# Rebalancing the tanh additions between ScalarE and VectorE in the later quarters, with new places for ScalarE's softmax, gate and router steps

A Trainium2 kernel in raw Bass, reviewed for correctness before it was run.

## The reference

~~~python
import numpy as np
import jax
import jax.numpy as jnp
def _softmax(x, axis=-1):
    return jax.nn.softmax(x, axis=axis)
def _gelu(x):
    return jax.nn.gelu(x, approximate=True)
def _silu(x):
    return jax.nn.silu(x)
def _sigmoid(x):
    return jax.nn.sigmoid(x)
def _layernorm(x, axis=-1, eps=1e-05):
    m = jnp.mean(x, axis=axis, keepdims=True)
    v = jnp.var(x, axis=axis, keepdims=True)
    return (x - m) / jnp.sqrt(v + eps)
def _scatter_add(tgt, idx, src, axis=0):
    return tgt.at[idx].add(src)
def _segment_sum(src, seg, n):
    return jax.ops.segment_sum(src, seg, n)
kernel_name = 'mk_flamingo_gated_d1_seqx_r4_8d9d30'
def setup_inputs(seed: int=0):
    np.random.seed(seed)
    _w = jnp.asarray
    def _rec_inputs():
        import jax
        import jax.numpy as jnp
        _rk = jax.random.key(seed)
        x = -0.0005207 + 1.001 * jax.random.normal(jax.random.fold_in(_rk, 1), (2, 1024, 256), jnp.float32)
        _lenS = 1024 - jax.random.randint(jax.random.fold_in(_rk, 7), (2,), 0, max(1, 1024 // 4) + 1, jnp.int32)
        _lenS2 = 77 - jax.random.randint(jax.random.fold_in(_rk, 8), (2,), 0, max(1, 77 // 4) + 1, jnp.int32)
        _ctx_1024P = jax.random.normal(jax.random.fold_in(_rk, 12), (2, 16, 256), jnp.float32)
        _ctx_1024c = jax.random.dirichlet(jax.random.fold_in(_rk, 512), 0.3 * jnp.ones((16,), jnp.float32), (2, 77))
        _ctx_1024t = jnp.einsum('bsk,bkd->bsd', _ctx_1024c, _ctx_1024P)
        _ctx_1024t = _ctx_1024t * jax.lax.rsqrt(jnp.mean(jnp.square(_ctx_1024t)) + 1e-12) * 0.953939
        ctx_1024 = 0.00191187 + 0.999416 * (_ctx_1024t + 0.3 * jax.random.normal(jax.random.fold_in(_rk, 612), (2, 77, 256), jnp.float32))
        _validS = jnp.arange(1024)[None, :] < _lenS[:, None]
        _validS2 = jnp.arange(77)[None, :] < _lenS2[:, None]
        _causal = jnp.tril(jnp.ones((1024, 1024), dtype=bool))
        mask_BxS_ff1 = jnp.where(jnp.ones((2, 1024), dtype=bool), 1.0, 0.0).astype(jnp.float32)
        mask_BxS2_ik0 = jnp.where(jnp.broadcast_to(_validS2[:, :], (2, 77)), 0, 1).astype(jnp.int32)
        _g = jax.random.normal(jax.random.fold_in(_rk, 9001), (2, 1), jnp.float32)
        _g = jnp.sign(_g) * jnp.maximum(jnp.abs(_g), 1.0) + (_g == 0) * 1.0
        g_xattn = _g[0]
        g_ffn = _g[1]
        return (x, ctx_1024, mask_BxS_ff1, mask_BxS2_ik0, g_xattn, g_ffn)
    x, ctx_1024, mask_BxS_ff1, mask_BxS2_ik0, g_xattn, g_ffn = _rec_inputs()
    def _L0_xattn_setup():
        import jax, jax.numpy as jnp
        import numpy as np
        B, F, T, D = (8, 64, 32, 256)
        NEG = -1e+30
        key = jax.random.key(seed)
        ks = jax.random.split(key, 10)
        s = 1.0 / np.sqrt(D)
        return {'features': jax.random.normal(ks[0], (B, F, D), jnp.float32), 'masks': jnp.ones((B, F), jnp.float32), 'textual_features': jax.random.normal(ks[1], (B, T, D), jnp.float32), 'q_masks': jax.random.randint(ks[2], (B, T), 0, 2, jnp.int32), 'Ws': jax.random.normal(ks[3], (D, D), jnp.float32) * s, 'W': jax.random.normal(ks[4], (D, D), jnp.float32) * s, 'w': jax.random.normal(ks[5], (D, 1), jnp.float32) * s, 'b': jax.random.normal(ks[6], (1, D), jnp.float32) * s, 'Wcw': jax.random.normal(ks[7], (1, D), jnp.float32) * s, 'bcw': jnp.zeros((1,), jnp.float32), 'Wcb': jax.random.normal(ks[8], (1, D), jnp.float32) * s, 'bcb': jnp.zeros((1,), jnp.float32)}
    _L0_xattn_all = _L0_xattn_setup()
    _L0_xattn_in = {k: v for k, v in _L0_xattn_all.items() if k in ('Ws', 'W', 'w', 'b', 'Wcw', 'bcw', 'Wcb', 'bcb')}
    del _L0_xattn_all
    def _L0_ffn_setup():
        import jax, jax.numpy as jnp
        import numpy as np
        B, S, D, E, K = (4, 512, 256, 8, 2)
        H = 4 * D
        key = jax.random.key(seed)
        k0, k1, k2, k3 = jax.random.split(key, 4)
        x = jax.random.normal(k0, (B, S, D), dtype=jnp.float32)
        router_w = jax.random.normal(k1, (E, D), dtype=jnp.float32) * 0.02
        w1 = jax.random.normal(k2, (E, H, D), dtype=jnp.float32) * 0.02
        w2 = jax.random.normal(k3, (E, D, H), dtype=jnp.float32) * 0.02
        return {'x': x, 'router_w': router_w, 'w1': w1, 'w2': w2}
    _L0_ffn_all = _L0_ffn_setup()
    _L0_ffn_in = {k: v for k, v in _L0_ffn_all.items() if k in ('router_w', 'w1', 'w2')}
    del _L0_ffn_all
    return {'x': x, 'ctx_1024': ctx_1024, 'mask_BxS_ff1': mask_BxS_ff1, 'mask_BxS2_ik0': mask_BxS2_ik0, 'g_xattn': g_xattn, 'g_ffn': g_ffn, 'L0_xattn_Ws': _L0_xattn_in['Ws'], 'L0_xattn_W': _L0_xattn_in['W'], 'L0_xattn_w': _L0_xattn_in['w'], 'L0_xattn_b': _L0_xattn_in['b'], 'L0_xattn_Wcw': _L0_xattn_in['Wcw'], 'L0_xattn_bcw': _L0_xattn_in['bcw'], 'L0_xattn_Wcb': _L0_xattn_in['Wcb'], 'L0_xattn_bcb': _L0_xattn_in['bcb'], 'L0_ffn_router_w': _L0_ffn_in['router_w'], 'L0_ffn_w1': _L0_ffn_in['w1'], 'L0_ffn_w2': _L0_ffn_in['w2']}
def reference(x, ctx_1024, mask_BxS_ff1, mask_BxS2_ik0, g_xattn, g_ffn, L0_xattn_Ws, L0_xattn_W, L0_xattn_w, L0_xattn_b, L0_xattn_Wcw, L0_xattn_bcw, L0_xattn_Wcb, L0_xattn_bcb, L0_ffn_router_w, L0_ffn_w1, L0_ffn_w2):
    import jax
    import jax.numpy as jnp
    def _L0_xattn_ref(features, masks, textual_features, q_masks, Ws, W, w, b, Wcw, bcw, Wcb, bcb):
        import jax, jax.numpy as jnp
        import numpy as np
        B, F, T, D = (8, 64, 32, 256)
        NEG = -1e+30
        txt_proj = jnp.einsum('btd,de->bte', textual_features, Ws)
        feat_proj = jnp.einsum('bfd,de->bfe', features, W)
        h = jnp.tanh(txt_proj[:, None, :, :] + feat_proj[:, :, None, :] + b[None, None, :, :][..., 0, :])
        rho = jnp.einsum('bftd,d->bft', h, w[:, 0])
        qm = q_masks.astype(jnp.float32)
        rho = rho + (1.0 - qm)[:, None, :] * NEG
        att = jax.nn.softmax(rho, axis=-1)
        txt_h = jnp.einsum('bft,btd->bfd', att, textual_features)
        w_s = jnp.tanh(jnp.einsum('bfd,od->bfo', txt_h, Wcw) + bcw)
        b_s = jnp.tanh(jnp.einsum('bfd,od->bfo', txt_h, Wcb) + bcb)
        return w_s * features + b_s
    def _L0_ffn_ref(x, router_w, w1, w2):
        import jax, jax.numpy as jnp
        import numpy as np
        B, S, D, E, K = (4, 512, 256, 8, 2)
        H = 4 * D
        b, s, d = x.shape
        e = router_w.shape[0]
        logits = jnp.einsum('bsd,ed->bse', x, router_w)
        probs = jax.nn.softmax(logits, axis=-1)
        topk_vals, topk_idx = jax.lax.top_k(probs, K)
        x_flat = x.reshape(b * s, d)
        vals = topk_vals.reshape(b * s, K)
        idx = topk_idx.reshape(b * s, K)
        out = jnp.zeros_like(x_flat)
        for eid in range(e):
            w = jnp.sum(jnp.where(idx == eid, vals, jnp.zeros((), x.dtype)), axis=-1)
            h = jax.nn.gelu(x_flat @ w1[eid].T, approximate=False)
            y = h @ w2[eid].T
            out = out + w[:, None] * y
        return out.reshape(b, s, d)
    x = x + jnp.tanh(g_xattn[0]) * _L0_xattn_ref(_layernorm(x, axis=-1), mask_BxS_ff1, ctx_1024, mask_BxS2_ik0, L0_xattn_Ws, L0_xattn_W, L0_xattn_w, L0_xattn_b, L0_xattn_Wcw, L0_xattn_bcw, L0_xattn_Wcb, L0_xattn_bcb)
    x = x + jnp.tanh(g_ffn[0]) * _L0_ffn_ref(_layernorm(x, axis=-1), L0_ffn_router_w, L0_ffn_w1, L0_ffn_w2)
    return x
_drawn_inputs = setup_inputs
def setup_inputs(seed=0):
    import zlib
    import numpy as np
    out = dict(_drawn_inputs(seed))
    spreads = {}
    factors = {'L0_xattn_b': 8.0, 'L0_ffn_router_w': 2.678}
    for name, (base, spread) in spreads.items():
        noise = np.random.default_rng([zlib.crc32(name.encode()), seed]).standard_normal(out[name].shape)
        drawn = base * np.exp(spread * noise) if base else spread * noise
        out[name] = jnp.asarray(drawn.astype(out[name].dtype))
    for name, factor in factors.items():
        out[name] = (out[name] * factor).astype(out[name].dtype)
    return out
~~~

## The kernel before

This version passed the check below.

Parts that the change does not touch are left out, as marked.

~~~python
from contextlib import ExitStack
import concourse.bass as bass
from concourse import mybir
ALU = mybir.AluOpType
ACT = mybir.ActivationFunctionType
AX = mybir.AxisListType
F32 = mybir.dt.float32
I32 = mybir.dt.int32
U32 = mybir.dt.uint32
P = 128
B, S, D, T = 2, 1024, 256, 77
E, H = 8, 1024
DC, HC = D // P, H // P
NTOK = B * S
QT = 512
NQ, TPQ = NTOK // QT, QT // P
CG = 4
RS = -(-T // CG)
TP = RS * CG
NBLK = RS * DC
HB = 4
NEG = 1e30
FILL = -3e38
EPS = 1e-5
TABLES = (5, 6, 6)
BASE = (0, 5, 11, 17)
SURE = 17
def worst_case():
    lost = {0}
    for n, q, base in zip(TABLES, (1, 2, 3), BASE):
        after = set()
        for w in lost:
            left = 2 * QT * q - P * base + w
            for f in range(max(0, -(-(left - E * (P - 1)) // P)), left // P + 1):
# ... lines 35 to 37 left out
                elif q == len(TABLES):
                    raise AssertionError("a partial tile in the last early table")
                else:
                    least = -(-short * (left - P * f) // E)
                    after |= set(range(w, w + max(0, P * short - least) + 1))
        lost = after
    return SURE + max((2 * NTOK - P * SURE + w + E * (P - 1)) // P for w in lost)
NT = worst_case()
NT_LAST = NT - SURE
TABLES = TABLES + (NT_LAST,)
CAP = NTOK + P
PADROW = E * CAP
NROWS = PADROW + P
META = 1 + E
ROW = D + META
P_LINKS = 1
FIRST_Q, FIRST_K = 1, 22
def in_register(eng, value):
    return value if isinstance(value, int) else eng.to_reg(value)
class Link:
    def __init__(self, eng, sem, base):
        self.eng, self.sem, self.base, self.n = eng, sem, base, 0
    def __call__(self, ins, first=None):
        self.n += 1
        ins.then_inc(self.sem, 1)
        value = self.base + self.n
        if first:
            value = in_register(self.eng, value)
            self.eng.wait_ge(*first)
        self.eng.wait_ge(self.sem, value)
def flamingo_moe(nc, x, ctxT, mask, columns, scalars, Ws, W, router, w1, w2, out):
    with ExitStack() as ctx:
        def sb(name, shape, dt=F32):
            return ctx.enter_context(nc.sbuf_tensor(name, shape, dt))
        def sem(name):
            return ctx.enter_context(nc.semaphore(name))
        w1_st = sb("w1_st", [P, 2, DC, H])
        w2_sb = sb("w2_sb", [P, E, HC, D])
        featT = sb("featT", [P, DC, NQ, QT])
        hbuf = sb("hbuf", [P, HB, CG, QT])
        x_res = sb("x_res", [P, TPQ, D])
        x2T = sb("x2T", [P, DC, QT])
        rows = sb("rows", [P, TPQ, ROW])
        W_sb = sb("W_sb", [P, DC, D])
        sc = sb("sc", [P, TPQ, TP])
        tmp = sb("tmp", [P, 2, TPQ, TP])
        rhoT = tmp[:].rearrange("p a t c -> p (a t c)")[:, 0:QT]
        ident = sb("ident", [P, P])
        before = sb("before", [P, P])
        ones = sb("ones", [P, P])
        wpad = sb("wpad", [P, DC, 64])
        txtb = sb("txtb", [P, DC, B, TP])
        cwb = sb("cwb", [P, B, 2, TP])
        mneg = sb("mneg", [P, B, TP])
        cols = sb("cols", [P, 4, DC])
        rT = sb("rT", [P, DC, E])
        gs = sb("gs", [P, 4])
        tg = sb("tg", [P, 2])
        negh = sb("negh", [P, TPQ])
        stats = sb("stats", [P, TPQ, 6])
        mv = sb("mv", [P, NTOK // P, 2])
        var = sb("var", [P, TPQ])
        rstd = sb("rstd", [P, NTOK // P])
        stats2 = sb("stats2", [P, TPQ, 6])
        mv2 = sb("mv2", [P, TPQ, 2])
        var2 = sb("var2", [P, TPQ])
        rstd2 = sb("rstd2", [P, TPQ])
        mx = sb("mx", [P, TPQ])
        den = sb("den", [P, TPQ])
        ws = sb("ws", [P, 2, TPQ])
        wt = sb("wt", [P, 2, TPQ])
        ab = sb("ab", [P, 3, TPQ])
        lg = sb("lg", [P, TPQ, E])
        top = sb("top", [P, TPQ, E])
        topi = sb("topi", [P, TPQ, E], U32)
        topf = sb("topf", [P, TPQ, 2])
        pick = sb("pick", [P, 3, TPQ, E])
        dl = sb("dl", [P, TPQ, E])
        zs = sb("zs", [P, TPQ])
        cum = sb("cum", [P, TPQ + 1, E])
        pos = sb("pos", [P, TPQ, E])
        sel = tmp[:].rearrange("p a t c -> p (a t c)")[:, 0:2 * TPQ * E].rearrange(
            "p (a t e) -> p a t e", a=2, t=TPQ)
        slotf = sb("slotf", [P, 2, TPQ])
        slot = sb("slot", [P, 2, TPQ], I32)
        region = sb("region", [P, E])
        tokid = sb("tokid", [P, NTOK // P], I32)
        iota8 = sb("iota8", [P, E])
        iotan = sb("iotan", [P, NT_LAST])
        iota16 = sb("iota16", [P, 2 * E])
        left = sb("left", [P, E])
        full_i = sb("full_i", [P, E], I32)
        full = sb("full", [P, E])
        key = sb("key", [P, E])
        beats = sb("beats", [P, E, E])
        first = sb("first", [P, 2 * E])
        end = sb("end", [P, 2 * E])
        length = sb("length", [P, 2 * E])
        taken = sb("taken", [P, 2 * E])
        grain = sb("grain", [P, 2 * E])
        start = sb("start", [P, E])
        shift = sb("shift", [P, E])
        place_at = sb("place_at", [P, 2 * E])
        worked = sb("worked", [P, E])
        owns = sb("owns", [P, 2, NT_LAST, 2 * E])
        what = sb("what", [P, 2, NT_LAST, 2 * E])
        tabf = sb("tabf", [P, 2, NT_LAST])
        tab_e = sb("tab_e", [P, NT], I32)
        tab_r = sb("tab_r", [P, NT], I32)
        tab_o = sb("tab_o", [P, NT, E])
        pad_r = sb("pad_r", [P, E], I32)
        pad = sb("pad", [P, ROW])
        xs = sb("xs", [P, 2, ROW])
        xsT = sb("xsT", [P, DC, P])
        meta = sb("meta", [P, 4, 2])
        gates = sb("gates", [P, 2, E])
        hgT = sb("hgT", [P, 2, HC, P])
        y_sb = sb("y_sb", [P, 2, D])
        xp = hgT[:, 1].rearrange("p c d -> p (c d)").rearrange("p (t d) -> p t d", t=TPQ)
        xnT = hgT[:, 0].rearrange("p c d -> p (c d)").rearrange("p (c k) -> p c k", c=DC)
        Ws_sb = x2T[:].rearrange("p c k -> p (c k)")[:, 0:DC * D].rearrange("p (c d) -> p c d", c=DC)
        ctx_sb = x2T[:].rearrange("p c k -> p (c k)")[:, DC * D:DC * (D + B * TP)].rearrange("p (c t) -> p c t", c=DC)
        wrep = x_res[:].rearrange("p t d -> p (t d)")[:, 0:2 * DC * P].rearrange("p (k c m) -> p k c m", k=2, c=DC)
        mask_i = sc[:, 0:B, :].bitcast(I32)
        xn = rows[:, :, 0:D]
        scratch = nc.dram_tensor("row_scratch", [NROWS, ROW], F32, kind="Internal").ap()
        def bank(name, n=1):
            return ctx.enter_context(nc.psum_tensor(name, [P, n * 512], F32))
        rho = [bank("rho0"), bank("rho1")]
        misc = [bank("misc0"), bank("misc1")]
        h_ps = bank("h_ps", 2)
        xsT_bank = bank("xsT_bank")
        y_bank = bank("y_bank")
        y_ps = y_bank[:, 0:D]
        xsT_ps = xsT_bank[:, 0:D]
        consts_in = sem("consts_in")
        x_in = sem("x_in")
        text_in = sem("text_in")
        W_in = sem("W_in")
        w_in = sem("w_in")
        fill_in = sem("fill_in")
        pads_in = sem("pads_in")
        pool_const = sem("pool_const")
        dve_const = sem("dve_const")
        gate_t = sem("gate_t")
        setup_ps = sem("setup_ps")
        setup_sb = sem("setup_sb")
        p_link = sem("p_link")
        mv_ok = sem("mv_ok")
        s_link = sem("s_link")
        r_link = sem("r_link")
        padrow_ok = sem("padrow_ok")
        var1_ok = sem("var1_ok")
        rstd1_ok = sem("rstd1_ok")
        xn_ok = sem("xn_ok")
        xnT_ps_ok = sem("xnT_ps_ok")
        xnT_sb_ok = sem("xnT_sb_ok")
        feat_ps_ok = sem("feat_ps_ok")
        feat_sb_ok = sem("feat_sb_ok")
        sum_ok = sem("sum_ok")
        h_ok = sem("h_ok")
        h_used = sem("h_used")
        rhoT_ok = sem("rhoT_ok")
        rho_ps_ok = sem("rho_ps_ok")
        shifted_ok = sem("shifted_ok")
        exp_ok = sem("exp_ok")
        ws_ok = sem("ws_ok")
        wt_ok = sem("wt_ok")
        xres_in = sem("xres_in")
        x1_ok = sem("x1_ok")
        x1_out = sem("x1_out")
        rstd2_ok = sem("rstd2_ok")
        x2_ok = sem("x2_ok")
        x2T_ps_ok = sem("x2T_ps_ok")
        x2T_sb_ok = sem("x2T_sb_ok")
        lg_ps_ok = sem("lg_ps_ok")
        pick_ok = sem("pick_ok")
        rexp_ok = sem("rexp_ok")
        count_ps_ok = sem("count_ps_ok")
        rows_ok = sem("rows_ok")
        scattered = sem("scattered")
        table_ok = sem("table_ok")
        xs_in = [sem("xs_in0"), sem("xs_in1")]
        w1_in = [sem("w1_in0"), sem("w1_in1")]
        xsT_ps_ok = sem("xsT_ps_ok")
        xsT_ok = sem("xsT_ok")
        h_ps_ok = sem("h_ps_ok")
        hg_ok = sem("hg_ok")
        meta_ok = sem("meta_ok")
        y_ps_ok = sem("y_ps_ok")
        y_ok = sem("y_ok")
        added = sem("added")
        N_CONST = 4
        POOL_CONSTS = 11
        DVE_CONSTS = 5
        x_rows = x.rearrange("b s d -> (b s) d").rearrange("(t p) d -> p t d", p=P)
        out_rows = out.rearrange("(t p) d -> p t d", p=P)
        PE_P = {13 * k + d: (k + 1, s) for k in range(NQ - 1)
                for d, s in ((1, "turn"), (4, "project0"), (6, "project1"))}
        DVE_P = {13 * k + d: (k + 1, s) for k in range(NQ - 1)
                 for d, s in ((0, "stats"), (3, "norm"), (6, "turned"), (9, "projected0"), (11, "projected1"))}
        PE_S = {4: "turn_x2", 5: "logits", 7: "count"}
        ACT_S = {(1, 2): "exp", (2, 3): "tanh", (8, 1): "exp_router"}
        DVE_S = {3: ("scores_out",), 4: ("mask",), 5: ("gates",), 6: ("x1", "stats"), 8: ("x2",), 9: ("x2T",),
                 10: ("top2",), 11: ("place",), 14: ("ranks",), 16: ("table",)}
        UP = tuple(62 + 8 * i for i in range(5)) + tuple(106 + 8 * i for i in range(7))
        EARLY = len(UP)
        TURN = (59,) + tuple(u + 3 for u in UP[:4]) + tuple(u - 5 for u in UP[5:]) + (UP[-1] + 3,)
        DOWN = tuple(u + 12 for u in UP[:4]) + (102,) + tuple(u + 12 for u in UP[5:])
        GELU = tuple(u + 6 for u in UP)
        XOUT = tuple(t + 5 for t in TURN)
        YOUT = tuple(d + 7 for d in DOWN)
        LAST = NQ * NBLK
        PE_TILE = {}
        for name, places in (("up0", UP), ("up1", tuple(u + 2 for u in UP)), ("turn", TURN),
                             ("down0", DOWN), ("down1", tuple(d + 2 for d in DOWN))):
            for i, g in enumerate(places):
                if g < LAST:
                    PE_TILE.setdefault(g, []).append((name, i))
        ACT_TILE = {g: i for i, g in enumerate(GELU) if g < LAST}
        DVE_TILE = {}
        for name, places in (("x", XOUT), ("y", YOUT)):
            for i, g in enumerate(places):
                if g < LAST:
                    DVE_TILE.setdefault(g, []).append((name, i))
        assert sum(len(v) for v in PE_TILE.values()) == 5 * EARLY + 1 - 3
        assert len(ACT_TILE) == EARLY - 1 and sum(len(v) for v in DVE_TILE.values()) == 2 * EARLY + 1 - 3
        DIRECT0 = range(0, NBLK, 3)
        def summed(q, k):
            n = CG if k // DC < RS - 1 else T - CG * (RS - 1)
            if q == 0:
                return n, n - (1 if n == CG and k in DIRECT0 else 0)
            return n, n - (3 if k < 7 else 1 if k < 13 else 0)
        QUADS = (NT - 1 - (SURE + 1)) // 4
        LOOP_END = SURE + 1 + 4 * QUADS
        block = ctx.enter_context(nc.Block())
        @block.sync
        def _(sp):
            sp.dma_start(xp, x_rows[:, 0:TPQ, :]).then_inc(x_in, 16)
            sp.dma_start(Ws_sb, Ws.rearrange("(c p) e -> p c e", p=P)).then_inc(text_in, 16)
            sp.dma_start(ctx_sb.rearrange("p c (b t) -> p (c b) t", b=B)[:, :, 0:T], ctxT).then_inc(text_in, 16)
            sp.dma_start(cols[:], columns).then_inc(consts_in, 16)
            sp.dma_start(W_sb[:], W.rearrange("(c p) e -> p c e", p=P)).then_inc(W_in, 16)
            sp.dma_start(mask_i[:, :, 0:T], mask.partition_broadcast(P)).then_inc(consts_in, 16)
            sp.dma_start(gs[:], scalars.partition_broadcast(P)).then_inc(consts_in, 16)
            sp.dma_start(rT[:], router).then_inc(consts_in, 16)
            for q in range(1, NQ):
                sp.wait_ge(xn_ok, q)
                sp.dma_start(xp, x_rows[:, TPQ * q:TPQ * (q + 1), :]).then_inc(x_in, 16)
            for e in range(E):
                sp.dma_start(w2_sb[:, e], w2[:, e]).then_inc(w_in, 16)
            sp.wait_ge(pool_const, POOL_CONSTS)
            sp.dma_start(scratch[PADROW:NROWS, :], pad[:]).then_inc(fill_in, 16)
            def res_load(q):
                if q == 0:
                    sp.wait_ge(setup_ps, 4)
                else:
                    sp.wait_ge(x1_out, 16 * q)
                    sp.wait_ge(x2_ok, q)
                sp.dma_start(x_res[:], x_rows[:, TPQ * q:TPQ * (q + 1), :]).then_inc(xres_in, 16)
            def x1_store(q):
                sp.wait_ge(x1_ok, q + 1)
                sp.dma_start(out_rows[:, TPQ * q:TPQ * (q + 1), :], x_res[:]).then_inc(x1_out, 16)
            def pads(nth):
                sp.wait_ge(padrow_ok, nth + 1)
                for e in range(E):
                    r = sp.value_load(pad_r[0:1, e:e + 1], min_val=0, max_val=NROWS - P)
                    sp.dma_start(scratch[bass.ds(r, P), :], pad[:]).then_inc(pads_in, 16)
            def settled(q, padded):
                sp.wait_ge(table_ok, q + 1)
                sp.wait_ge(pads_in, 16 * E * padded)
                sp.wait_ge(scattered, 16 * 2 * TPQ * (q + 1))
                sp.wait_ge(x1_out, 16 * (q + 1))
            def xs_load(i, par):
                if not (isinstance(i, int) and i < 2):
                    sp.wait_ge(meta_ok, 2 * i - 2)
                r = sp.value_load(tab_r[0:1, bass.ds(i, 1)], min_val=0, max_val=NROWS - P)
                sp.dma_start(xs[:, par, :], scratch[bass.ds(r, P), :]).then_inc(xs_in[par], 16)
                e = sp.value_load(tab_e[0:1, bass.ds(i, 1)], min_val=0, max_val=E - 1)
                if not (isinstance(i, int) and i < 2):
                    sp.wait_ge(hg_ok, i - 1)
                sp.dma_start(w1_st[:, par], w1[:, bass.ds(e, 1)].rearrange("p o c m -> p (o c) m")).then_inc(w1_in[par], 16)
            res_load(0)
            x1_store(0)
            res_load(1)
            pads(0)
            sp.wait_ge(fill_in, 16)
            settled(0, 1)
            for i in range(0, 5):
                xs_load(i, i % 2)
            x1_store(1)
            res_load(2)
            pads(1)
            settled(1, 2)
            for i in range(5, 9):
                xs_load(i, i % 2)
            x1_store(2)
            res_load(3)
            for i in range(9, 11):
                xs_load(i, i % 2)
            settled(2, 2)
            for i in range(11, 15):
                xs_load(i, i % 2)
            x1_store(3)
            for i in range(15, 17):
                xs_load(i, i % 2)
            pads(2)
            settled(3, 3)
            xs_load(SURE, SURE % 2)
            with sp.Fori(0, QUADS) as n:
                for u in range(1, 5):
                    xs_load(SURE + u + 4 * n, (SURE + u) % 2)
            for i in range(LOOP_END, NT):
                xs_load(i, i % 2)
        @block.gpsimd
        def _(pool):
            g = nc.gpsimd
            g.memset(negh[:], -0.5).then_inc(pool_const, 1)
            g.memset(ident[:], 0.0).then_inc(pool_const, 1)
            g.memset(ones[:], 1.0).then_inc(pool_const, 1)
            pool.wait_ge(pool_const, 3)
            g.affine_select(out=ident[:], in_=ident[:], compare_op=ALU.not_equal, fill=1.0, base=0,
                            pattern=[[-1, P]], channel_multiplier=1).then_inc(pool_const, 1)
            g.affine_select(out=before[:], in_=ones[:], compare_op=ALU.is_gt, fill=0.0, base=0,
                            pattern=[[1, P]], channel_multiplier=-1).then_inc(pool_const, 1)
            g.iota(tokid[:], pattern=[[P, NTOK // P]], base=0, channel_multiplier=1).then_inc(pool_const, 1)
            g.iota(iota8[:], pattern=[[1, E]], base=0, channel_multiplier=0,
                   allow_small_or_imprecise_dtypes=True).then_inc(pool_const, 1)
            g.iota(iotan[:], pattern=[[1, NT_LAST]], base=0, channel_multiplier=0,
                   allow_small_or_imprecise_dtypes=True).then_inc(pool_const, 1)
            g.memset(pad[:], 0.0).then_inc(pool_const, 1)
            g.iota(iota16[:], pattern=[[0, 2], [1, E]], base=0, channel_multiplier=0,
                   allow_small_or_imprecise_dtypes=True).then_inc(pool_const, 1)
            pool.wait_ge(pool_const, 9)
            g.iota(pad[:, D:D + 1].bitcast(I32), pattern=[[0, 1]], base=NTOK,
                   channel_multiplier=1).then_inc(pool_const, 1)
            pool.wait_ge(pool_const, POOL_CONSTS)
            pool.dma_start(out[NTOK:NTOK + P, :], pad[:, 0:D]).then_inc(added, 16)
            for q in range(NQ):
                pool.wait_ge(var1_ok, q + 1)
                g.tensor_tensor(rstd[:, TPQ * q:TPQ * (q + 1)], var[:], negh[:], ALU.pow).then_inc(rstd1_ok, 1)
            def root(q):
                pool.wait_ge(x1_ok, q + 1)
                g.tensor_tensor(rstd2[:], var2[:], negh[:], ALU.pow).then_inc(rstd2_ok, 1)
            def scatter(q):
                pool.wait_ge(pool_const, POOL_CONSTS)
                if q in (1, 2):
                    for i in (BASE[q] - 2, BASE[q] - 1):
                        pool.wait_ge(xs_in[i % 2], 16 * (i // 2 + 1))
                pool.wait_ge(rows_ok, q + 1)
                for t in range(TPQ):
                    for k in range(2):
                        g.indirect_dma_start(
                            out=scratch, out_offset=bass.IndirectOffsetOnAxis(ap=slot[:, k, t:t + 1], axis=0),
                            in_=rows[:, t, :], in_offset=None).then_inc(scattered, 16)
            def add(i, slot4):
                y_count, add_count = in_register(pool, i + 1), in_register(pool, 16 * (i + 1))
                pool.wait_ge(pool_const, POOL_CONSTS)
                pool.wait_ge(y_ok, y_count)
                pool.wait_ge(added, add_count)
                g.indirect_dma_start(
                    out=out, out_offset=bass.IndirectOffsetOnAxis(ap=meta[:, slot4, 0:1].bitcast(I32), axis=0),
                    in_=y_sb[:, slot4 % 2, :], in_offset=None, compute_op=ALU.add).then_inc(added, 16)
            root(0)
            scatter(0)
            root(1)
            add(0, 0)
            add(1, 1)
            scatter(1)
            for i in range(2, 5):
                add(i, i % 4)
            root(2)
            add(5, 1)
            scatter(2)
            for i in range(6, 11):
                add(i, i % 4)
            root(3)
            add(11, 3)
            add(12, 0)
            scatter(3)
            for i in range(13, SURE + 1):
                add(i, i % 4)
            with pool.Fori(0, QUADS) as n:
                for u in range(1, 5):
                    add(SURE + u + 4 * n, (SURE + u) % 4)
            for i in range(LOOP_END, NT):
                add(i, i % 4)
            pool.wait_ge(added, 16 * (NT + 1))
        @block.scalar
        def _(act):
            s = nc.scalar
            act.wait_ge(consts_in, 16 * N_CONST)
            s.activation(tg[:], gs[:, 0:2], ACT.Tanh).then_inc(gate_t, 1)
            def tanh_block(q, k, bb):
                act.wait_ge(sum_ok, NBLK * q + k + 1)
                n, m = summed(q, k)
                r, c = k // DC, k % DC
                at = 0
                if m:
                    h = hbuf[:, k % HB, 0:m, :]
                    ins = s.activation(h, h, ACT.Tanh)
                    if m == n:
                        ins.then_inc(h_ok, 1)
                    if q and (k, at) in ACT_S:
                        settle(ACT_S[k, at], q - 1)
                for j in range(m, n):
                    ins = s.activation(hbuf[:, k % HB, j, :], featT[:, c, q, :],
                                       ACT.Tanh, bias=txtb[:, c, bb, CG * r + j:CG * r + j + 1])
                    at += 1
                    if j == n - 1:
                        ins.then_inc(h_ok, 1)
                    if q and (k, at) in ACT_S:
                        settle(ACT_S[k, at], q - 1)
            def settle(step, q):
                if step == "exp":
                    act.wait_ge(shifted_ok, q + 1)
                    s.activation(sc[:], sc[:], ACT.Exp).then_inc(exp_ok, 1)
                elif step == "tanh":
                    act.wait_ge(ws_ok, q + 1)
                    s.activation(wt[:], ws[:], ACT.Tanh).then_inc(wt_ok, 1)
                elif step == "exp_router":
                    act.wait_ge(pick_ok, q + 1)
                    s.activation(dl[:], dl[:], ACT.Exp).then_inc(rexp_ok, 1)
            def gelu(i, par):
                act.wait_ge(h_ps_ok, i + 1)
                if not (isinstance(i, int) and i < 2):
                    act.wait_ge(y_ps_ok, i - 1)
                s.activation(hgT[:, par].rearrange("p c k -> p (c k)"), h_ps[:], ACT.Gelu).then_inc(hg_ok, 1)
            for q in range(NQ):
                for k in range(NBLK):
                    tanh_block(q, k, q // 2)
                    if NBLK * q + k in ACT_TILE:
                        i = ACT_TILE[NBLK * q + k]
                        gelu(i, i % 2)
            gelu(11, 1)
            settle("exp", NQ - 1)
            gelu(12, 0)
            settle("tanh", NQ - 1)
            gelu(13, 1)
            gelu(14, 0)
            settle("exp_router", NQ - 1)
            for i in range(15, SURE + 1):
                gelu(i, i % 2)
# ... lines 481 to 486 left out
        def _(pe):
# ... lines 488 to 502 left out
            def prepare(step, q):
                if step == "turn":
                    pe.wait_ge(xn_ok, q + 1)
                    for c in range(DC):
# ... lines 507 to 510 left out
                        ins.then_inc(xnT_ps_ok, 1)
                else:
                    if q == 0:
                        pe.wait_ge(W_in, 16)
# ... lines 515 to 520 left out
            def rho_block(q, k):
                r, c = k // DC, k % DC
                pe.wait_ge(h_ok, NBLK * q + k + 1)
                n = CG if r < RS - 1 else T - CG * (RS - 1)
                for j in range(n):
                    last = r == RS - 1 or (r == RS - 2 and j >= T - CG * (RS - 1))
# ... lines 527 to 584 left out
            def expert(i):
                return pe.value_load(tab_e[0:1, bass.ds(i, 1)], min_val=0, max_val=E - 1)
            def quarter(q):
                e = None
                if q:
                    settle("turn_scores", q - 1)
                for k in range(NBLK):
# ... lines 592 to 602 left out
                    for name, i in todo:
                        if name == "turn":
                            turn_x(i, i % 2, i // 2 + 1)
                        elif name in ("up0", "up1"):
                            up(i, i % 2, i // 2 + 1, int(name[-1]))
                        else:
                            down(i, i % 2, int(name[-1]), e)
            def step(i, slot4, count, following, early=lambda: None, halfway=lambda: None, late=lambda: None,
# ... lines 611 to 650 left out
        def _(dve):
# ... lines 652 to 683 left out
            def prepare(step, q):
# ... lines 685 to 702 left out
                elif step == "turned":
                    for c in range(DC):
                        dve.wait_ge(xnT_ps_ok, DC * q + c + 1)
                        v.tensor_copy(xnT[:, c, :], misc[c][:]).then_inc(xnT_sb_ok, 1)
                else:
                    e = int(step[-1])
                    dve.wait_ge(feat_ps_ok, DC * q + e + 1)
# ... lines 710 to 720 left out
            def settle(step, q, bb):
                def wide(a, n, axis=2):
                    shape = list(a.shape)
                    shape.insert(axis, n)
                    return a.unsqueeze(axis).to_broadcast(shape)
                if step == "scores_out":
                    dve.wait_ge(h_used, NBLK * (q + 1))
                    v.tensor_copy(rhoT, rho[q % 2][:]).then_inc(rhoT_ok, 1)
                elif step == "mask":
                    dve.wait_ge(rho_ps_ok, q + 1)
                    scores = misc[0][:].rearrange("p (n j r) -> p n r j", n=TPQ, j=CG)[:, :, 0:RS, :]
                    m = wide(mneg[:, bb if isinstance(bb, int) else bass.ds(bb, 1), :].rearrange(
                        "p (r j) -> p r j" if isinstance(bb, int) else "p o (r j) -> p (o r) j", j=CG), TPQ, 1)
                    link(v.tensor_tensor(sc[:].rearrange("p n (r j) -> p n r j", j=CG), scores, m, ALU.add))
                    link(v.tensor_reduce(mx[:], sc[:], AX.X, ALU.max))
                    v.tensor_tensor(sc[:], sc[:], wide(mx[:], TP), ALU.subtract).then_inc(shifted_ok, 1)
                elif step == "gates":
                    dve.wait_ge(exp_ok, q + 1)
                    v.tensor_reduce(den[:], sc[:], AX.X, ALU.add)
                    for k in range(2):
                        cw = cwb[:, bb, k, :] if isinstance(bb, int) else cwb[:, bass.ds(bb, 1), k, :].rearrange(
                            "p o t -> p (o t)")
                        ins = v.tensor_tensor(tmp[:, k], sc[:], wide(cw, TPQ, 1), ALU.mult)
# ... lines 744 to 881 left out
            def quarter(q):
                for k in range(NBLK):
# ... lines 884 to 886 left out
                    for name, i in DVE_TILE.get(NBLK * q + k, ()):
                        if name == "x":
                            x_out(i, i % 4)
                        else:
                            y_out(i, i % 4)
                    sum_block(q, k, q // 2)
# ... lines 893 to 945 left out
def kernel(**inputs):
# ... lines 947 to 950 left out
    def column(v):
        return v.reshape(DC, P).T
    laid = {
        "x": a["x"],
# ... lines 955 to 965 left out
    for name, v in laid.items():
        v = np.ascontiguousarray(v)
        arrays["in_" + name] = v
        args.append(nc.dram_tensor("in_" + name, v.shape, mybir.dt.from_np(v.dtype), kind="ExternalInput").ap())
    out = nc.dram_tensor("out_0", (NTOK + P, D), F32, kind="ExternalOutput").ap()
    flamingo_moe(nc, *args, out)
    r = run_bass_kernel_spmd(nc, [arrays], core_ids=[0])
    return r.results[0]["out_0"][:NTOK].reshape(B, S, D)
~~~

## The change

In quarters 1 to 3 the additive-attention blocks share their feature-plus-text additions between VectorE and ScalarE, where ScalarE takes a column directly through the activation's bias. The change spreads the 27 direct columns evenly, one per block for blocks 0 to 26, where they had been crowded into the first thirteen blocks. ScalarE now moves through the early blocks at a different pace. Its three steps for the previous quarter (softmax exp, gate tanh, router exp) therefore move to later blocks, close to when VectorE has their operands ready.

~~~diff
--- before.py
+++ after.py
@@ -236,9 +236,9 @@
                 for d, s in ((1, "turn"), (4, "project0"), (6, "project1"))}
         DVE_P = {13 * k + d: (k + 1, s) for k in range(NQ - 1)
                  for d, s in ((0, "stats"), (3, "norm"), (6, "turned"), (9, "projected0"), (11, "projected1"))}
         PE_S = {4: "turn_x2", 5: "logits", 7: "count"}
-        ACT_S = {(1, 2): "exp", (2, 3): "tanh", (8, 1): "exp_router"}
+        ACT_S = {(2, 0): "exp", (4, 0): "tanh", (10, 1): "exp_router"}
         DVE_S = {3: ("scores_out",), 4: ("mask",), 5: ("gates",), 6: ("x1", "stats"), 8: ("x2",), 9: ("x2T",),
                  10: ("top2",), 11: ("place",), 14: ("ranks",), 16: ("table",)}
         UP = tuple(62 + 8 * i for i in range(5)) + tuple(106 + 8 * i for i in range(7))
         EARLY = len(UP)
@@ -266,9 +266,9 @@
         def summed(q, k):
             n = CG if k // DC < RS - 1 else T - CG * (RS - 1)
             if q == 0:
                 return n, n - (1 if n == CG and k in DIRECT0 else 0)
-            return n, n - (3 if k < 7 else 1 if k < 13 else 0)
+            return n, n - (1 if k < 27 else 0)
         QUADS = (NT - 1 - (SURE + 1)) // 4
         LOOP_END = SURE + 1 + 4 * QUADS
         block = ctx.enter_context(nc.Block())
         @block.sync
~~~

## The check

The check is the build for the chip, then a run in the instruction-level simulator with its race detector on. The run must end, and the outputs must be finite and agree with the reference within bounds. The ways it can end:

A. it passes
B. a data race: two accesses to the same memory (SBUF, PSUM or DRAM) that nothing orders, a PSUM bank conflict among them
C. a semaphore race: a wait that different increments can meet, or an increment or clear that is not ordered with a wait and can change what the wait sees
D. deadlock or hang: instructions wait on each other for ever, whether the build finds the cycle, the simulator stops, or the run times out
E. NaN or inf turns up in an output or on the way
F. wrong values: finite, but they differ from the reference by more than the check allows
G. a read of memory that was never written or still holds another tile's data, or an access out of bounds
H. the build refuses the kernel: no space, an operand or instruction that the hardware rules do not allow, or a check of the builder such as low-precision accumulation
I. the chip stops the program with an error

## The review, before the run

**Are the moved steps still issued, and once each?** `RS` is 20 and `NBLK` is 40. For q ≥ 1 and k < 27, `summed` now gives n = 4, m = 3. `tanh_block` therefore tests `(k, 0)` after the wide activation and `(k, 1)` after the single direct one. The keys `(2, 0)`, `(4, 0)` and `(10, 1)` are each met exactly once per quarter. The old keys `(1, 2)` and `(2, 3)` would never be met under the new split, but both were replaced. The last quarter's steps after the loop are untouched.

**h_ok counts.** When m < n, the increment sits on `j == n - 1`. When m == n, it sits on the wide activation. That is one per block, including k = 27..37 (4 of 4) and k = 38, 39 (1 of 1). m is never 0, so the path through `if m:` always runs.

**Deadlock, the main risk.** VectorE's steps for block k come before `sum_block(q, k, ...)`, and ScalarE's block k waits for `sum_ok` of that block.
- exp: ScalarE needs sums 0..2 and `shifted_ok` from "mask" at VectorE block 4. VectorE waits for `exp_ok` in "gates" at block 5. Sum 4 needs only hbuf block 0 freed, and ScalarE has already produced that block.
- tanh: ScalarE needs sum 4, issued before "gates" at 5, and then `ws_ok`. The gate result is used by "x1" at 6. Sum 5 needs block 1 freed, which is available.
- router exp: ScalarE needs sum 10 and `pick_ok`. "top2" runs at VectorE block 10, ahead of sum 10, and "place" runs at 11. Sum 10 needs block 6 freed, and TensorE passes block 6 before "count" at its block 7.

This last one is the tightest. It would close a cycle if the wait for `rexp_ok` stood inside "top2", because sum 10 would then never be issued. That body is not shown. The separate steps "top2", "place" and "ranks" suggest the wait is in a later one.

**Gelu order.** GELU places are 68, 76, 84, 92, 100, 112, 120, 128 and so on. At q = 2, the tanh at 84 still precedes `gelu(2)` at 84, and the router exp at 90 precedes `gelu(3)` at 92. At q = 3, `gelu(7)` at 128 now precedes the router exp at 130, which is a reversal. `gelu(7)` needs `up1` of tile 7 at TensorE block 124 and `down1` of tile 5 at 120. TensorE's `turn_x2` at 124 waits only for "x2" at VectorE 128. None of these needs the router exp of that quarter. Sync's `hg_ok` waits follow gelu positions, which did not move.

**hbuf.** A direct column is written by ScalarE after `sum_ok`. The kernel already relies on that ordering for slot reuse in quarter 0 and in the old k < 13 blocks. Column 3 returns to VectorE at k = 27, under the same reuse rule.

**featT and txtb.** All `DVE_P` keys are at most 37, so features for quarters 1 to 3 are complete in quarter 0. Direct reads in blocks 13..26 happen behind `sum_ok`. The bias index `CG * r + 3` is at most 55, inside TP = 80. No later writer is visible.

**sc, ws/wt, dl.** Each keeps its handshake pair (`shifted_ok`/`exp_ok`, `ws_ok`/`wt_ok`, `pick_ok`/`rexp_ok`), with unchanged counts of q + 1. A later ScalarE position implies more completed ScalarE work behind each step's own increment, so a wait on `exp_ok`, `wt_ok` or `rexp_ok` covers no less than before.

**PSUM.** The direct activations read and write SBUF only. Gelu and `h_ps` ordering by `h_ps_ok`/`hg_ok` is unchanged, so there is no new bank conflict.

**Numerics.** The Trainium skill's page on ScalarE activation tables says the bias enters through one fp32 fused multiply-add. At unit scale that rounds like the VectorE addition, so top-2 choices should not move. Direct columns per quarter stay at 7·3 + 6 = 27.

**Least trust:** `(10, 1): "exp_router"` against the unshown place of the `rexp_ok` wait.

Chances: A 0.90, B 0.02, C 0.01, D 0.05, E 0.003, F 0.01, G 0.002, H 0.004, I 0.001.
Forecast: A

## The result

The version passed the check. It also gave the right result on a Trainium2 chip.

## An earlier try

An earlier version of this change deadlocked:

~~~text
DeadlockException: Deadlock detected!
simulate(): machine quiescent with 52 timeline(s) still parked — deadlock:
  core 0 I-1258: parked on SemWait { wait: SyncWait { sync_type: semaphore, id: 144, ant_name: Some("rows_ok"), wait_mode: sem_ge_imm, wait_value: Some(1), wait_reg: None }, receive_overhead_ns: 8 }
  core 0 I-1674: parked on SemWait { wait: SyncWait { sync_type: semaphore, id: 124, ant_name: Some("sum_ok"), wait_mode: sem_ge_imm, wait_value: Some(52), wait_reg: None }, receive_overhead_ns: 8 }
  core 0 I-1676: parked on DeviceAcquire { device: Engine { engine: Activation, component: WAIT_STAGE }, role: OTHER, parts: DeviceParts { mask: 65535, mode: 0 } }
  core 0 I-1677: parked on DeviceAcquire { device: Engine { engine: Activation, component: WAIT_STAGE }, role: OTHER, parts: DeviceParts { mask: 65535, mode: 0 } }
  core 0 I-1679: parked on DeviceAcquire { device: Engine { engine: Activation, component: WAIT_STAGE }, role: OTHER, parts: DeviceParts { mask: 65535, mode: 0 } }
  core 0 I-1680: parked on DeviceAcquire { device: Engine { engine: Activation, component: WAIT_STAGE }, role: OTHER, parts: DeviceParts { mask: 65535, mode: 0 } }
[cut]
~~~

From that version to this one:

~~~diff
--- before.py
+++ after.py
@@ -231,19 +231,19 @@
         POOL_CONSTS = 11
         DVE_CONSTS = 5
         x_rows = x.rearrange("b s d -> (b s) d").rearrange("(t p) d -> p t d", p=P)
         out_rows = out.rearrange("(t p) d -> p t d", p=P)
         PE_P = {13 * k + d: (k + 1, s) for k in range(NQ - 1)
                 for d, s in ((1, "turn"), (4, "project0"), (6, "project1"))}
         DVE_P = {13 * k + d: (k + 1, s) for k in range(NQ - 1)
                  for d, s in ((0, "stats"), (3, "norm"), (6, "turned"), (9, "projected0"), (11, "projected1"))}
         PE_S = {4: "turn_x2", 5: "logits", 7: "count"}
-        ACT_S = {(2, 0): "exp", (4, 0): "tanh", (11, 0): "exp_router"}
+        ACT_S = {(2, 0): "exp", (4, 0): "tanh", (10, 1): "exp_router"}
         DVE_S = {3: ("scores_out",), 4: ("mask",), 5: ("gates",), 6: ("x1", "stats"), 8: ("x2",), 9: ("x2T",),
                  10: ("top2",), 11: ("place",), 14: ("ranks",), 16: ("table",)}
         UP = tuple(62 + 8 * i for i in range(5)) + tuple(106 + 8 * i for i in range(7))
         EARLY = len(UP)
         TURN = (59,) + tuple(u + 3 for u in UP[:4]) + tuple(u - 5 for u in UP[5:]) + (UP[-1] + 3,)
         DOWN = tuple(u + 12 for u in UP[:4]) + (102,) + tuple(u + 12 for u in UP[5:])
         GELU = tuple(u + 6 for u in UP)
         XOUT = tuple(t + 5 for t in TURN)
         YOUT = tuple(d + 7 for d in DOWN)
~~~

## Which parts matter

Each of these was run through the same check:

- the change without its part at lines 240 to 240 (from `ACT_S = {(1, 2): "exp", (2, 3): "tanh", (8, 1): "exp_router"}`) of the kernel before: deadlocked ("DeadlockException: Deadlock detected! / simulate(): machine quiescent with 63 timeline(s) still parked — deadlock: /   core 0 I-1254: parked on SemWait { wait: SyncWait { sync_type: semaphore, id: 134, ant_name: Some("x1_ok"), wait_mode: sem_ge_imm, wait_value: Some(1), wait_reg: None }, receive_overhead_ns: 35 }")
- the change without its part at lines 270 to 270 (from `return n, n - (3 if k < 7 else 1 if k < 13 else 0)`) of the kernel before: passed the check

## Why

**The router step is the tight place, and the earlier try decides it.** In `tanh_block`, ScalarE first runs `act.wait_ge(sum_ok, NBLK * q + k + 1)`, then the wide tanh, then any step keyed `(k, 0)`, then the direct column and any step keyed `(k, 1)`. So a step at block k always stands behind VectorE's sum of block k.

The earlier try keyed the router exp at `(11, 0)`. Its message shows ScalarE parked on `sum_ok` with value 52. With `NBLK` = 40 that is 40·1 + 11 + 1, which is quarter 1, block 11.

In code order on ScalarE, the wait for sum 11 comes first and `s.activation(dl[:], dl[:], ACT.Exp).then_inc(rexp_ok, 1)` comes after it. On VectorE, `11: ("place",)` comes before `sum_block(q, 11, ...)`. If "place" waits for `rexp_ok`, VectorE cannot issue sum 11 until ScalarE has done the exp, and ScalarE cannot reach the exp until sum 11 is there.

The wait on `rows_ok` with value 1 in the same message fits `scatter(0)` on GpSimd, which comes later in the chain and is a consequence.

The present version keys the step at `(10, 1)`. ScalarE then needs only sum 10, waits for `pick_ok` and issues the exp before it waits for sum 11. The "top2" step stands under VectorE key 10, ahead of sum 10. The cycle is open, and the run ended. By reading, `(10, 0)` would be open too (not run).

**The other two moves obey the same bound.** "exp" at `(2, 0)` needs sum 2. "gates" at VectorE key 5 waits with `dve.wait_ge(exp_ok, q + 1)` ahead of sum 5, so a key at ScalarE block 5 or later would close a like cycle (not run). "tanh" at `(4, 0)` needs sum 4, which is issued before "gates" makes `ws`.

**A key must also exist.** Under the new `summed`, blocks below 27 have n = 4 and m = 3, so `at` takes only 0 and 1. The run without the `ACT_S` part kept `(1, 2)` and `(2, 3)` beside the new split and deadlocked on `x1_ok` with value 1. Neither key is ever met, so neither exp nor gate tanh is issued inside quarters 1 to 3. "gates" at key 5 then waits for an exp that does not come, and "x1" at key 6 is never reached. A membership test such as `(k, at) in ACT_S` that misses raises nothing when the kernel is built.

**The reverse is harmless.** The run without the `summed` part passed. Under the old split, every block below 13 had a wide activation and at least one direct column, so `at` reached 0 at blocks 2 and 4 and reached 1 at block 10. All three new keys were met there. The new split therefore needs new keys, while the new keys do not need the new split.

**Numbers.** The count of direct columns per later quarter stays at 7·3 + 6 = 27, and 27 blocks with one column give the same. The direct path uses `bias=txtb[:, c, bb, CG * r + j:CG * r + j + 1]`. The Trainium skill's page "ScalarE: Activation LUTs" gives scale and bias as one fused multiply-add with a single rounding, so at unit scale it rounds as one fp32 addition does. The check passed.

**Not settled.** The bodies of "top2" and "place" and the start of VectorE's `quarter` are left out, so that VectorE's steps for a block stand ahead of that block's sum is inferred too. The printed part of the deadlock message has no line identifiable as VectorE's, so the wait for `rexp_ok` in "place" is inferred from key 11 and the parked sum 52. No timing is shown, so whether the even spread makes the kernel faster is open.

## On a chip

The version gave the right result on a Trainium2 chip, so correctness there rests on that run and not on the simulator alone. Neither result gives a time, so what the new balance and the moved steps cost or save on the chip rests on nothing shown.

## The review in hindsight

The review forecast A and was right. The step that decided it was the router paragraph: "'top2' runs at VectorE block 10, ahead of sum 10, and 'place' runs at 11." It placed the ScalarE step between those two and asked which sum it stood behind. It also named `(10, 1): "exp_router"` as the place of least trust, and the earlier try at `(11, 0)` shows that this was where the margin was one block.

It also saw that the old keys "would never be met under the new split", which the run without the `ACT_S` part bears out.

One gap is real. It tested whether a wait inside "top2" would close the cycle, but did not state the upper bound on the other side: a key at block 11 stands behind sum 11, which "place" precedes. With that bound written down, the chosen key is seen to lie in the last block that works.

## What to carry to other kernels

When a step on one engine is keyed to a place in a shared block loop, write down the last sum it stands behind and the first wait on the other engine that needs its result. The step must be issued before its own engine waits for any sum that the producer issues after that wait; here one block later deadlocked. When a change alters how many instructions a block emits, check that every key into that count is still met, because a missed key drops the step silently when the kernel is built; here the loss showed as a deadlock in the simulator.
